# A change to a kernel

A Trainium2 kernel in Tile for eight cores. Each change is traced through the code before it is run; then its result is given, and at the end why.

## The inputs

From the reference program:

~~~python
kernel_name = 'mk_adj_preln_d1_adj_256_335a5b'
_drawn_inputs = setup_float32
def setup_float32(seed: int = 0):
    np.random.seed(seed)
    _w = jnp.asarray
    def _rec_inputs():
        import jax
        import jax.numpy as jnp
        _gk = jax.random.key(0)
        x = -0.000929 + 1 * jax.random.normal(jax.random.fold_in(_gk, 1), (8192, 256), jnp.float32)
        _a = jax.random.bernoulli(jax.random.fold_in(_gk, 2), 0.00390625, (8192, 8192))
        _a = jnp.logical_or(_a, jnp.eye(8192, dtype=bool))
        _af = _a.astype(jnp.float32)
        _af = _af * jax.random.uniform(jax.random.fold_in(_gk, 3), (8192, 8192), jnp.float32, 0.05, 1)
        adj = _af
        return x, adj
    x, adj = _rec_inputs()
    def _L0_gnn_setup():
        import jax, jax.numpy as jnp
        import numpy as np
        N = 4096
        IN = 256
        H = 8
        D = 32
        ALPHA = 0.2
        key = jax.random.key(0)
        ks = jax.random.split(key, 9)
        xav = lambda k, sh: jax.random.normal(k, sh, jnp.float32) * np.float32(np.sqrt(2.0 / (sh[0] + sh[-1])))
        return {'x': jax.random.normal(ks[0], (N, IN), jnp.float32), 'adj_matrix': jax.random.uniform(ks[1], (N, N), jnp.float32), 'W': xav(ks[2], (H * D, IN)), 'We': xav(ks[3], (H, 1)), 'be': jnp.zeros((H,), jnp.float32), 'a_src': xav(ks[4], (H, D)), 'a_dst': xav(ks[5], (H, D)), 'Wr': xav(ks[6], (H * D, IN)), 'br': jnp.zeros((H * D,), jnp.float32)}
    _L0_gnn_all = _L0_gnn_setup()
    _L0_gnn_in = {k: v for k, v in _L0_gnn_all.items() if k in ('W', 'We', 'be', 'a_src', 'a_dst', 'Wr', 'br', )}
    del _L0_gnn_all
    return {
        "x": x,
        "adj": adj,
        "L0_gnn_W": _L0_gnn_in["W"],
        "L0_gnn_We": _L0_gnn_in["We"],
        "L0_gnn_be": _L0_gnn_in["be"],
        "L0_gnn_a_src": _L0_gnn_in["a_src"],
        "L0_gnn_a_dst": _L0_gnn_in["a_dst"],
        "L0_gnn_Wr": _L0_gnn_in["Wr"],
        "L0_gnn_br": _L0_gnn_in["br"],
    }
def setup_float32(seed=0):
    import zlib
    import numpy as np
    out = dict(_drawn_inputs(seed))
    spreads = {'L0_gnn_be': (0.0, 0.8), 'L0_gnn_br': (0.0, 0.1)}
    factors = {'L0_gnn_We': 3.947, 'L0_gnn_a_src': 2.776}
    for name, (base, spread) in spreads.items():
        noise = np.random.default_rng([zlib.crc32(name.encode()), seed]).standard_normal(out[name].shape)
        drawn = base * np.exp(spread * noise) if base else spread * noise
        out[name] = jnp.asarray(drawn.astype(out[name].dtype))
    for name, factor in factors.items():
        out[name] = (out[name] * factor).astype(out[name].dtype)
    return out
def setup_inputs():
    return {k: jnp.asarray(v).astype(jnp.bfloat16) for k, v in setup_float32(0).items()}
~~~

## The kernel

This version passes the check below.

~~~python
import collections
import contextlib
import concourse.bass as bass
from concourse import mybir
BF = mybir.dt.bfloat16
F16 = mybir.dt.float16
F32 = mybir.dt.float32
U32 = mybir.dt.uint32
ACT = mybir.ActivationFunctionType
ALU = mybir.AluOpType
AX = mybir.AxisListType
NCORE = 8
N = 8192
R = N // NCORE
NT = R // 128
F = 256
H = 8
D = 32
FH = F + H
TW = FH
PW = F + 2 * H
NP = 32
GQ = 4
HP = NP // GQ
KR = 36
KL = 40
L = 56
KO = L - KR
CG = KR - KO
NS = NP + KR
NFL = 64 + CG + 2
BIG = 1.0e30
FMIN = 1.17549435e-38
def input_shard_spec():
    return {
        "x": (("core_a", "core_b", "hbm"), None),
        "adj": (("core_a", "core_b", "hbm"), None),
    }
def kernel(tc, ins, outs):
    nc = tc.nc
    x, adj = ins["x"], ins["adj"]
    W, We, be = ins["L0_gnn_W"], ins["L0_gnn_We"], ins["L0_gnn_be"]
    a_src, a_dst = ins["L0_gnn_a_src"], ins["L0_gnn_a_dst"]
    Wr, br = ins["L0_gnn_Wr"], ins["L0_gnn_br"]
    out = outs[0]
    groups = [list(range(NCORE))]
    table = nc.dram_tensor("node_table", [N, TW], BF)
    oall = nc.dram_tensor("out_all", [NT, NCORE, 128, F], BF)
    xrd = nc.dram_tensor("residual", [NT, 128, F], F32)
    lbounce = nc.dram_tensor("lbounce", [NT, 128 * NP], F16)
    adjv = adj[:, :].rearrange("(t p) c -> p t c", p=128)
    outer = contextlib.ExitStack()
    es = contextlib.ExitStack()
    with outer, es:
        cst = outer.enter_context(tc.sbuf_pool(name="cst", bufs=1))
        pad = es.enter_context(tc.sbuf_pool(name="pad", bufs=3))
        pc = es.enter_context(tc.sbuf_pool(name="pc", bufs=2))
        pO = es.enter_context(tc.sbuf_pool(name="pO", bufs=1))
        ET = mybir.EngineType
        with tc.manual_schedule(engines={ET.Pool}):
            ident = cst.tile([128, 128], BF, name="ident")
            nc.gpsimd.memset(ident[:], 0.0)
            nc.gpsimd.affine_select(out=ident[:], in_=ident[:], compare_op=ALU.not_equal, fill=1.0, base=0,
                                    pattern=[[-1, 128]], channel_multiplier=1)
            hmask = cst.tile([128, 2, H], BF, name="hmask")
            nc.gpsimd.memset(hmask[:], 1.0)
            nc.gpsimd.affine_select(out=hmask[:], in_=hmask[:], compare_op=ALU.is_ge, fill=0.0, base=0,
                                    pattern=[[128, 2], [-D, H]], channel_multiplier=1)
            nc.gpsimd.affine_select(out=hmask[:], in_=hmask[:], compare_op=ALU.is_ge, fill=0.0, base=D - 1,
                                    pattern=[[-128, 2], [D, H]], channel_multiplier=-1)
            pks = []
            for hf in range(2):
                pk = cst.tile([128, 4096], U32, name=f"pk{hf}")
                nc.gpsimd.iota(pk[:], pattern=[[1024, 4], [1, 8], [8, 128]], base=hf * 4096, channel_multiplier=0)
                pks.append(pk)
        w_f = cst.tile([128, H], F32, name="w_f")
        id16 = cst.tile([128, 128], F16, name="id16")
        wI = cst.tile([128, H, 128], BF, name="wI")
        w_bf = cst.tile([128, H], BF, name="w_bf")
        nc.scalar.dma_start(out=w_bf[:], in_=We[:, :].rearrange("h o -> o h").to_broadcast([128, H]))
        with tc.manual_schedule(engines={ET.Pool}):
            nc.gpsimd.tensor_copy(w_f[:], w_bf[:])
            nc.gpsimd.tensor_copy(id16[:], ident[:])
            for h in range(H):
                nc.gpsimd.tensor_scalar(wI[:, h, :], ident[:], w_f[:, h:h + 1], None, op0=ALU.mult)
        pcol_i = cst.tile([128, 2], mybir.dt.int32, name="pcol_i")
        nc.gpsimd.iota(pcol_i[:], pattern=[[1, 2]], base=0, channel_multiplier=8)
        pcol = cst.tile([128, 2], F32, name="pcol")
        nc.vector.tensor_copy(pcol[:], pcol_i[:])
        ones1 = cst.tile([1, 128], BF, name="ones1")
        nc.vector.memset(ones1[:], 1.0)
        onec = cst.tile([128, 1], BF, name="onec")
        nc.vector.memset(onec[:], 1.0)
        s_hl = cst.tile([128, NT, 2, H], BF, name="s_hl")
        T = cst.tile([128, NCORE, NT * TW], BF, name="T")
        pD = es.enter_context(tc.sbuf_pool(name="pD", bufs=4))
        early = contextlib.ExitStack()
        pE = early.enter_context(tc.sbuf_pool(name="pE", bufs=8))
        a_early = []
        def load(t, i, pool):
            a_in = pool.tile([128, 2048], BF, name="a_in")
            nc.sync.dma_start(out=a_in[:], in_=adjv[:, t, i * 2048:(i + 1) * 2048])
            return a_in
        lists, gds, jfs, a_next = {}, {}, {}, []
        fl = cst.tile([128, NFL], F32, name="fl")
        nc.gpsimd.memset(fl[:], 0.0)
        def load_piece(t, c):
            a_in = a_next.pop(0) if a_next else pad.tile([128, 1024], BF, name="a_pc")
            nc.sync.dma_start(out=a_in[:], in_=adjv[:, t, c * 1024:(c + 1) * 1024])
            return a_in
        def pack_piece(c, a_in):
            hi = pks[c // 4][:].bitcast(BF).rearrange("p (c two) -> p c two", two=2)[:, :, 1]
            c0 = (c % 4) * 1024
            nc.scalar.activation(hi[:, c0:c0 + 1024], a_in, ACT.Relu)
        def top(s, cands):
            c0 = s % 32 * 128
            nc.vector.max(cands[:, s, :], pks[s // 32][:].bitcast(F32)[:, c0:c0 + 128])
        pend = collections.deque()
        def fill(n):
            for _ in range(min(n, len(pend))):
                pend.popleft()()
        def merge(t, cands):
            sl = pc.tile([128, NP + KL], F32, name="sl", bufs=8)
            res = pc.tile([128, 168], F32, name="res", bufs=1)
            lu = pc.tile([128, NP], U32, name="lu")
            lf = pc.tile([128, NP], F16, name="lf")
            c4 = cands[:].rearrange("p (a b) k -> p a b k", b=2)
            V = nc.vector
            do = pend.append
            do(lambda: V.tensor_tensor(res[:, 0:32], c4[:, :, 0, 0], c4[:, :, 1, 0], op=ALU.min))
            do(lambda: V.tensor_copy(res[:, 32:160].rearrange("p (k s) -> p k s", k=2),
                                     cands[:].rearrange("p s k -> p k s")[:, 1:3, :]))
            do(lambda: V.max(res[:, 160:168], cands[:, :, 3:8]))
            do(lambda: V.tensor_tensor(fl[:, 0:64], fl[:, 0:64], cands[:, :, 7], op=ALU.max))
            do(lambda: V.tensor_tensor(sl[:, 0:NP], c4[:, :, 0, 0], c4[:, :, 1, 0], op=ALU.max))
            def round_max(r):
                return lambda: V.max(sl[:, NP + 8 * r:NP + 8 * r + 8], res[:])
            def round_drop(r):
                return lambda: V.match_replace(res[:], sl[:, NP + 8 * r:NP + 8 * r + 8], res[:], 0.0)
            extra = [
                lambda: V.tensor_scalar(lu[:], sl[:, 0:NP].bitcast(U32), 0x3F9, None, op0=ALU.bitwise_and),
                lambda: V.tensor_copy(lf[:], lu[:]),
                lambda: nc.scalar.dma_start(out=lbounce[t, :].rearrange("(g p s) -> p g s", g=GQ, p=128),
                                            in_=lf[:].rearrange("p (g s) -> p g s", g=GQ)),
            ]
            do(lambda: V.tensor_tensor(fl[:, NFL - 1:NFL], fl[:, NFL - 1:NFL], res[:, 167:168], op=ALU.max))
            for r in range(KL // 8):
                do(round_max(r))
                if r < KL // 8 - 1:
                    if extra:
                        do(extra.pop(0))
                    do(round_drop(r))
            pend.extend(extra)
            if t % 2:
                do(lambda: V.tensor_copy(res[:, 0:KR], sl[:, NP:NS][:, ::-1]))
            do(lambda: V.tensor_tensor(fl[:, 64:65], fl[:, 64:65], sl[:, NP + KR:NP + KR + 1], op=ALU.max))
            if t % 2:
                do(lambda: V.tensor_copy(sl[:, NP:NS], res[:, 0:KR]))
            av = sl[:].bitcast(BF).rearrange("p (k two) -> p k two", two=2)[:, 0:NS, 1]
            lists[t] = (sl, av)
        def gather_rows(idx, n, name, bufs):
            gs = []
            for k0 in range(0, n, n // 2):
                g = pD.tile([128, n // 2, TW], BF, name=name, bufs=bufs)
                for k in range(n // 2):
                    nc.gpsimd.indirect_dma_start(
                        out=g[:, k, :], out_offset=None, in_=table[:, :],
                        in_offset=bass.IndirectOffsetOnAxis(ap=idx[:, k0 + k:k0 + k + 1], axis=0))
                gs.append(g)
            return gs
        def gather_own(idx):
            return gather_rows(idx, KO, "GO", 7)
        def gather_first(sl, av):
            ji = pc.tile([128, KR], U32, name="ji", bufs=8)
            nc.vector.tensor_scalar(ji[:], sl[:, NP:NS].bitcast(U32), 0x1FFF, None, op0=ALU.bitwise_and)
            jf = pc.tile([128, CG], F32, name="jf", bufs=4)
            nc.vector.scalar_tensor_tensor(jf[:], av[:, NP + KO:NS], 0.0, ji[:, KO:KR], op0=ALU.is_gt, op1=ALU.mult)
            return gather_own(ji), jf
        def gather_rest(slB, avB, avA, jfA):
            ji = pc.tile([128, KR], U32, name="ji", bufs=8)
            nc.vector.tensor_scalar(ji[:], slB[:, NP:NS].bitcast(U32), 0x1FFF, None, op0=ALU.bitwise_and)
            jf = pc.tile([128, CG], F32, name="jf", bufs=4)
            nc.vector.scalar_tensor_tensor(jf[:], avB[:, NP:NP + CG], 0.0, ji[:, 0:CG], op0=ALU.is_gt, op1=ALU.mult)
            nc.vector.tensor_tensor(jf[:], jf[:], jfA[:], op=ALU.add)
            idx = pc.tile([128, CG], U32, name="idx", bufs=4)
            nc.vector.tensor_scalar(idx[:], jf[:], float(N - 1), None, op0=ALU.min)
            ov = pc.tile([128, CG], F32, name="ov", bufs=1)
            nc.vector.scalar_tensor_tensor(ov[:], avA[:, NP + KO:NS], 0.0, avB[:, NP:NP + CG], op0=ALU.is_gt, op1=ALU.mult)
            nc.vector.tensor_tensor(fl[:, 65:65 + CG], fl[:, 65:65 + CG], ov[:], op=ALU.max)
            return [gather_rows(idx, CG, "GS", 4), gather_own(ji[:, CG:KR])]
        def finish_prep(t, cands):
            merge(t, cands)
            def gathers():
                u = t // 2
                if t % 2 == 0:
                    g0, jfs[u] = gather_first(*lists[t])
                    gds[u] = [g0]
                else:
                    gds[u] += gather_rest(*lists[t], lists[t - 1][1], jfs[u])
            pend.append(gathers)
        def new_cands():
            return pc.tile([128, 64, 8], F32, name="cands", bufs=1)
        ms = es.enter_context(tc.manual_schedule(engines={ET.DVE, ET.Activation, ET.PE}))
        with tc.sbuf_pool(name="pa", bufs=1) as pa, tc.sbuf_pool(name="pa2", bufs=3) as pa2, \
                tc.psum_pool(name="ppa", bufs=2) as ppa:
            tb = pa.tile([128, NT, TW], BF, name="tb")
            xs = pa.tile([128, NT, F], BF, name="xs")
            xv = x[:, :].rearrange("(t p) f -> p t f", p=128)
            nc.sync.dma_start(out=xs[:, 0:4, :], in_=xv[:, 0:4, :])
            nc.sync.dma_start(out=xs[:, 4:8, :], in_=xv[:, 4:8, :])
            af = pa.tile([128, 2, 2], BF, name="af")
            nc.scalar.dma_start(out=af[:, 0, :], in_=a_dst[:, :].rearrange("(c q) d -> (q d) c", c=2))
            nc.scalar.dma_start(out=af[:, 1, :], in_=a_src[:, :].rearrange("(c q) d -> (q d) c", c=2))
            w_nat = pa.tile([128, 2, F], BF, name="w_nat")
            nc.sync.dma_start(out=w_nat[:], in_=W[:, :].rearrange("(c p) k -> p c k", p=128))
            brow = pa.tile([1, PW + F], BF, name="brow")
            nc.vector.memset(brow[:], 0.0)
            nc.scalar.dma_start(out=brow[:, FH:PW], in_=be[:].unsqueeze(0))
            nc.scalar.dma_start(out=brow[:, PW:PW + F], in_=br[:].unsqueeze(0))
            wr_nat = pa.tile([128, 2, F], BF, name="wr_nat")
            nc.scalar.dma_start(out=wr_nat[:], in_=Wr[:, :].rearrange("(c p) k -> p c k", p=128))
            a_early = [load(i // 4, i % 4, pE) for i in range(8)]
            mv = pa.tile([128, NT, 2], F32, name="mv")
            sd = pa.tile([128, NT], F32, name="sd")
            rs = pa.tile([128, NT], F32, name="rs")
            nb = pa.tile([128, NT], F32, name="nb")
            def stats(ts):
                sts = [pa2.tile([128, 6], F32, name="st", bufs=4) for _ in ts]
                for t, st in zip(ts, sts):
                    nc.vector.bn_stats(st[:], xs[:, t, :])
                for t, st in zip(ts, sts):
                    nc.vector.bn_aggr(mv[:, t, :], st[:])
            def deviation(qs):
                nc.vector.tensor_scalar(sd[:, qs], mv[:, qs, 1], 1e-5, None, op0=ALU.add)
                nc.scalar.activation(sd[:, qs], sd[:, qs], ACT.Sqrt)
            def scales(qs):
                nc.vector.reciprocal(rs[:, qs], sd[:, qs])
                nc.vector.scalar_tensor_tensor(nb[:, qs], mv[:, qs, 0], -1.0, rs[:, qs], op0=ALU.mult, op1=ALU.mult)
            wT = pa.tile([128, 2, PW + F], BF, name="wT")
            def weights(src, off):
                for kc in range(2):
                    pt = ppa.tile([128, 2, 128], BF, name="pt")
                    for oc in range(2):
                        nc.tensor.transpose(pt[:, oc, :], src[:, oc, kc * 128:(kc + 1) * 128], ident[:])
                    nc.vector.tensor_copy(wT[:, kc, off:off + F], pt[:].rearrange("p c k -> p (c k)"))
                    if off == 0:
                        pw = ppa.tile([128, 2 * H], F32, name="psc")
                        for oc in range(2):
                            nc.tensor.matmul(pw[:], w_nat[:, oc, kc * 128:(kc + 1) * 128],
                                             ablk[:, oc, :, :].rearrange("p j h -> p (j h)"),
                                             start=oc == 0, stop=oc == 1)
                        nc.vector.tensor_copy(wT[:, kc, F:F + 2 * H], pw[:])
            yT = pa.tile([128, NT, 2, 128], BF, name="yT")
            tabv = table[:, :].rearrange("(r p t) c -> r p t c", r=NCORE, p=128)
            HT = NT // 2
            incs, pts, phs = [], {}, {}
            pieces = collections.deque((t, c) for t in range(2) for c in range(8))
            early_cands = new_cands()
            segs = collections.deque(range(64))
            def early_pack():
                if pieces:
                    t, c = pieces.popleft()
                    pack_piece(c, a_early[4 * t + c // 2][:, c % 2 * 1024:c % 2 * 1024 + 1024])
            def early_top(n):
                for _ in range(min(n, len(segs))):
                    top(segs.popleft(), early_cands)
            def scaled_rows(t):
                y = pa2.tile([128, F], BF, name="y")
                nc.vector.tensor_scalar(y[:], xs[:, t, :], rs[:, t:t + 1], nb[:, t:t + 1], op0=ALU.mult, op1=ALU.add)
                pts[t] = ppa.tile([128, 2, 128], BF, name="pt")
                for kc in range(2):
                    nc.tensor.transpose(pts[t][:, kc, :], y[:, kc * 128:(kc + 1) * 128], ident[:])
            def project(t):
                nc.vector.tensor_scalar(yT[:, t, :, :], pts.pop(t)[:], 0.0, None, op0=ALU.max)
                ph = ppa.tile([128, F], F32, name="ph")
                psc = ppa.tile([128, 2 * H], F32, name="psc")
                phs[t] = ph, psc
                for kc in range(2):
                    nc.tensor.matmul(ph[:], yT[:, t, kc, :], wT[:, kc, 0:F], start=kc == 0, stop=kc == 1)
                for kc in range(2):
                    nc.tensor.matmul(psc[:], yT[:, t, kc, :], wT[:, kc, F:PW], start=kc == 0, stop=False)
                nc.tensor.matmul(psc[:], ones1[:], brow[:, F:PW], start=False, stop=True)
            def rows_out(t):
                ph, psc = phs.pop(t)
                nc.scalar.copy(tb[:, t, 0:F], ph[:])
                nc.vector.tensor_scalar(tb[:, t, F:FH].bitcast(F16), psc[:, 0:H], -6.0e4, 6.0e4, op0=ALU.max, op1=ALU.min)
                nc.vector.tensor_copy(s_hl[:, t, 0, :], psc[:, H:2 * H])
                early_top(1)
                nc.vector.tensor_tensor(s_hl[:, t, 1, :], psc[:, H:2 * H], s_hl[:, t, 0, :], op=ALU.subtract)
                if t % HT == HT - 1:
                    incs.append(cc.remote_dma_broadcast_einops(
                        tabv[:, :, t + 1 - HT:t + 1, :].rearrange("r p t c -> r p (t c)"),
                        tb[:, t + 1 - HT:t + 1, :].rearrange("p t c -> p (t c)"),
                        remote_sem=rv, repeat="R p f -> S R p f"))
            lo, hi = slice(0, 4), slice(4, 8)
            stats(range(4))
            deviation(lo)
            stats(range(4, 8))
            deviation(hi)
            ablk = pa.tile([128, 2, 2, H], BF, name="ablk")
            for j in range(2):
                nc.vector.tensor_tensor(ablk[:, :, j, :], hmask[:], af[:, j, :].unsqueeze(2).to_broadcast([128, 2, H]),
                                        op=ALU.mult)
            weights(w_nat, 0)
            scales(lo)
            scales(hi)
            scaled_rows(0)
            scaled_rows(1)
            early_pack()
            with tc.collective(replica_groups=groups, shared_outs=[table[:, :]], sems=1) as cc:
                (rv,) = cc.sems
                for t in range(NT):
                    project(t)
                    if t + 2 < NT:
                        scaled_rows(t + 2)
                    early_top(1)
                    if t > 0:
                        rows_out(t - 1)
                    early_top(1)
                    early_pack()
                rows_out(NT - 1)
                cc.wait_inc(rv, sum(incs), acquire=[table[:, :]])
            early_top(2)
            weights(wr_nat, PW)
            xq = pa.tile([128, NT, F], F32, name="xq")
            a_next += [pad.tile([128, 1024], BF, name="a_pc") for _ in range(3)]
            for t in range(NT):
                pr = ppa.tile([128, F], F32, name="ph")
                for kc in range(2):
                    nc.tensor.matmul(pr[:], yT[:, t, kc, :], wT[:, kc, PW:PW + F], start=kc == 0, stop=False)
                nc.tensor.matmul(pr[:], ident[:], xs[:, t, :], start=False, stop=False)
                nc.tensor.matmul(pr[:], ones1[:], brow[:, PW:PW + F], start=False, stop=True)
                nc.scalar.copy(xq[:, t, :], pr[:])
            nc.scalar.dma_start(out=xrd[:, :, :].rearrange("t p f -> p t f"), in_=xq[:])
            for a_in in a_next:
                nc.scalar.copy(a_in[:, 0:1], xq[:, NT - 1, 0:1])
        early_top(64)
        finish_prep(0, early_cands)
        for _ in range(4):
            early_pack()
        fill(5)
        early_cands = new_cands()
        segs += range(64)
        while pend:
            fill(1)
            early_top(1)
            if len(segs) % 8 == 0:
                early_pack()
        while segs:
            early_top(1)
            if len(segs) % 8 == 0:
                early_pack()
        finish_prep(1, early_cands)
        fill(5)
        early.close()
        SPLIT = ((0, NP), (NP, NS))
        def empty_slots(t):
            mk = pc.tile([128, NS], BF, name="mk")
            nc.vector.tensor_scalar(mk[:], lists[t][1], 0.0, -BIG, op0=ALU.is_le, op1=ALU.mult)
            return mk
        def score0(t, b, mk):
            av = lists[t][1]
            k0, k1 = SPLIT[b]
            n = k1 - k0
            zp = psZ.tile([128, n, H], F32, name=f"zp{b}")
            nc.tensor.matmul(zp[:], ident[:], mk[:, k0:k1].unsqueeze(2).to_broadcast([128, n, H]), start=True, stop=False)
            for q in range(2):
                nc.tensor.matmul(zp[:], ident[:], s_hl[:, t, q, :].unsqueeze(1).to_broadcast([128, n, H]),
                                 start=False, stop=False)
            for h in range(H):
                nc.tensor.matmul(zp[:, :, h], wI[:, h, :], av[:, k0:k1], start=False, stop=False)
            return zp
        def add_target(zp, run):
            g, n, z0 = run
            b = int(z0 >= NP)
            k = z0 - SPLIT[b][0]
            nc.tensor.matmul(zp[:, k:k + n, :], id16[:], g[:, 0:n, F:FH].bitcast(F16), start=False,
                             stop=z0 + n == SPLIT[b][1])
        def onehot_masks(t, hf):
            n = 128 * NP // 2
            bc = pB.tile([128, n], F16, name="bc")
            nc.sync.dma_start(out=bc[:], in_=lbounce[t, hf * n:(hf + 1) * n].unsqueeze(0).to_broadcast([128, n]))
            oh = pB.tile([128, 2, n], BF, name="oh")
            for b in range(2):
                nc.vector.tensor_scalar(oh[:, b, :], bc[:], pcol[:, b:b + 1], None, op0=ALU.is_equal)
            return oh
        FIRST_PK = (NT - 2) * GQ + 1
        def onehot_rows(t, oh, g):
            p = t * GQ + g
            if p < FIRST_PK:
                G = pG.tile([128, HP, TW], BF, name="G")[:]
            elif p < FIRST_PK + 6:
                v = pks[(p - FIRST_PK) // 3][:].bitcast(BF)
                k0 = (p - FIRST_PK) % 3 * HP * TW
                G = v[:, k0:k0 + HP * TW].rearrange("p (s c) -> p s c", c=TW)
            else:
                G = pG.tile([128, HP, TW], BF, name="G")[:]
            ohv = oh[:].rearrange("p b (g e s) -> p b g e s", g=GQ // 2, s=HP)
            for s2 in range(HP // 2):
                pg = psG.tile([128, 2, 512], F32, name="pg")
                for q in range(2):
                    s = 2 * s2 + q
                    for b in range(2):
                        blk = 2 * (g * HP + s) + b
                        nc.tensor.matmul(pg[:, q, 0:TW], ohv[:, b, g % (GQ // 2), :, s],
                                         T[:, blk // NT, (blk % NT) * TW:(blk % NT + 1) * TW],
                                         start=b == 0, stop=b == 1)
                nc.scalar.copy(G[:, 2 * s2:2 * s2 + 2, :], pg[:, :, 0:TW])
            return G
        def new_z():
            return pc.tile([128, NS, H], F32, name="z", bufs=1)
        def leaky(z, zp, b):
            k0, k1 = SPLIT[b]
            nc.vector.tensor_tensor(z[:, k0:k1, :], z[:, k0:k1, :], zp[:], op=ALU.max)
        def scaled(z, zp, b):
            k0, k1 = SPLIT[b]
            nc.scalar.activation(z[:, k0:k1, :], zp[:], ACT.Copy, scale=0.2)
        def exps(z, P2, k0, k1, nm, l2):
            nc.vector.tensor_reduce(nm, z[:, k0:k1, :].rearrange("p k h -> p h k"), axis=AX.X, op=ALU.max, negate=True)
            for h in range(H):
                nc.scalar.activation(P2[:, k0:k1, h, :], z[:, k0:k1, h].unsqueeze(2).to_broadcast([128, k1 - k0, 2]),
                                     ACT.Exp, bias=nm[:, h:h + 1], accum_out=l2[:, h:h + 1])
        def new_weights():
            P2 = pc.tile([128, NS, H, 2], BF, name="P2")
            nm = pc.tile([128, 2, H], F32, name="nm", bufs=3)
            l2 = pc.tile([128, 2, H], F32, name="l2", bufs=3)
            return P2, nm, l2
        def weigh(P2, acc, run, shared, first=0, end=NS, later=False):
            g, n, z0 = run
            p2 = P2[:, z0:z0 + n, :, :]
            if shared is None:
                dst = g
            else:
                dst = shared
            v = lambda ap: ap[:, 0:n, 0:F].rearrange("p k (h d two) -> p k h d two", h=H, two=2)
            nc.vector.tensor_tensor(v(dst[:]), v(g[:]), p2.unsqueeze(3).to_broadcast([128, n, H, D // 2, 2]), op=ALU.mult)
            def add():
                for k in range(n):
                    nc.tensor.matmul(acc, ident[:], dst[:, k, 0:F], start=z0 + k == first, stop=z0 + k == end - 1)
            if later:
                return add
            add()
        def joint(nm, l2):
            nM = pc.tile([128, H], F32, name="nM", bufs=1)
            cw = pc.tile([128, 2, H], F32, name="cw")
            lc = pc.tile([128, 2, H], F32, name="lc", bufs=1)
            ls = pc.tile([128, H], F32, name="ls", bufs=1)
            two = lambda v: v[:].unsqueeze(1).to_broadcast([128, 2, H])
            return [
                lambda: nc.vector.tensor_tensor(nM[:], nm[:, 0, :], nm[:, 1, :], op=ALU.min),
                lambda: nc.vector.tensor_tensor(cw[:], two(nM), nm[:], op=ALU.subtract),
                lambda: nc.scalar.activation(cw[:], cw[:], ACT.Exp),
                lambda: nc.vector.tensor_tensor(lc[:], l2[:], cw[:], op=ALU.mult),
                lambda: nc.vector.tensor_tensor(ls[:], lc[:, 0, :], lc[:, 1, :], op=ALU.add),
                lambda: nc.vector.reciprocal(ls[:], ls[:]),
                lambda: nc.vector.tensor_tensor(cw[:], cw[:], two(ls), op=ALU.mult),
            ], cw
        def by_head(dst, acc, w):
            nc.vector.scalar_tensor_tensor(dst.rearrange("p (h d) -> p h d", h=H),
                                           acc.rearrange("p (h d) -> p h d", h=H), 2.0,
                                           w.unsqueeze(2).to_broadcast([128, H, D]), op0=ALU.mult, op1=ALU.mult)
        def normalize(t, accs, xr, l2, cw=None):
            o1 = pO.tile([128, F], F32, name="o1")
            if cw is None:
                rl = pc.tile([128, H], F32, name="rl")
                nc.vector.reciprocal(rl[:], l2[:, 0, :])
                by_head(o1[:], accs[0], rl[:])
            else:
                by_head(o1[:], accs[0], cw[:, 0, :])
                nc.vector.tensor_tensor(xr[:], xr[:], o1[:], op=ALU.add)
                by_head(o1[:], accs[1], cw[:, 1, :])
            ot = pO.tile([128, F], BF, name="ot", bufs=2)
            nc.vector.tensor_tensor(ot[:], o1[:], xr[:], op=ALU.add)
            with tc.collective(replica_groups=groups, shared_outs=[oall[t, :, :, :]], sems=1) as cc:
                (rv,) = cc.sems
                inc = cc.remote_dma_broadcast_einops(oall[t, :, :, :], ot[:], remote_sem=rv, repeat="R p f -> S R p f")
                cc.wait_inc(rv, inc, acquire=[oall[t, :, :, :]])
        def store(t, queue=nc.sync):
            queue.dma_start(out=out[:, :].rearrange("(r t p) f -> t r p f", r=NCORE, p=128)[t, :, :, :],
                              in_=oall[t, :, :, :])
        pG = es.enter_context(tc.sbuf_pool(name="pG", bufs=9))
        pB = es.enter_context(tc.sbuf_pool(name="pB", bufs=2))
        psG = es.enter_context(tc.psum_pool(name="psG", bufs=2))
        psA = es.enter_context(tc.psum_pool(name="psA", bufs=2))
        psZ = es.enter_context(tc.psum_pool(name="psZ", bufs=1))
        def first_rows(t):
            ohs = [onehot_masks(t, 0), onehot_masks(t, 1)]
            return [onehot_rows(t, ohs[g * 2 // GQ], g) for g in range(GQ)]
        def load_T(r):
            nc.sync.dma_start(out=T[:, r, :], in_=table[r * R:(r + 1) * R, :].rearrange("(p t) c -> p (t c)", p=128))
        todo = [(t, i) for t in range(2, NT) for i in range(4)]
        loads = collections.deque()
        state = {"load": 0, "pack": 0, "top": 0}
        def next_load():
            k = state["load"]
            if k < 2 * len(todo):
                loads.append(load_piece(todo[k // 2][0], k % 8))
                state["load"] += 1
        def next_pack():
            k = state["pack"]
            if k < 2 * len(todo):
                pack_piece(k % 8, loads.popleft()[:])
                state["pack"] += 1
                next_load()
        def next_top():
            k = state["top"]
            if k < len(todo):
                t, i = todo[k]
                if i == 0:
                    fill(5)
                    state["cands"] = new_cands()
                for q in range(16):
                    top(16 * i + q, state["cands"])
                    fill(1)
                state["top"] += 1
                next_pack()
                next_pack()
                if i == 3:
                    finish_prep(t, state["cands"])
        for _ in range(3):
            next_load()
        for i in range(6):
            next_pack()
            load_T(i)
        load_T(6)
        load_T(7)
        for i in range(4):
            next_top()
        fill(len(pend))
        mk = empty_slots(0)
        zps = [score0(0, b, mk) for b in range(2)]
        G = {0: first_rows(0)}
        row_queue = collections.deque((t, g) for t in range(1, NT) for g in range(GQ))
        halves = {}
        def produce(n):
            ps = [row_queue.popleft() for _ in range(n)]
            for t, g in ps:
                if g % (GQ // 2) == 0:
                    halves[t, g * 2 // GQ] = onehot_masks(t, g * 2 // GQ)
            for t, g in ps:
                G.setdefault(t, []).append(onehot_rows(t, halves[t, g * 2 // GQ], g))
        for i in range(4):
            next_top()
        fill(len(pend))
        own = ((KO // 2, KO // 2, CG // 2, CG // 2), (CG // 2, CG // 2, KO // 2, KO // 2))
        def slots(t):
            far = gds[t // 2][t % 2] + gds[t // 2][t % 2 + 1]
            return [(g, HP, HP * i) for i, g in enumerate(G[t])] + [(g, n, NP + z0) for g, n, z0 in zip(far, own[t % 2], (0, own[t % 2][0], 2 * own[t % 2][0], KR - own[t % 2][3]))]
        runs = slots(0)
        for run in runs:
            add_target(zps[int(run[2] >= NP)], run)
        z = new_z()
        for b in range(2):
            scaled(z, zps[b], b)
            leaky(z, zps[b], b)
        wts = new_weights()
        exps(z, wts[0], 0, NS, wts[1][:, 0, :], wts[2][:, 0, :])
        mk = empty_slots(1)
        zps = [score0(1, b, mk) for b in range(2)]
        prev = None
        quota = [4, 4, 3, 3, 2, 0, 0, 0]
        def open_tile(t):
            xr = pO.tile([128, F], F32, name="xr", bufs=2)
            nc.sync.dma_start(out=xr[:], in_=xrd[t, :, :])
            if t > 1:
                store(t - 2)
            return xr, psA.tile([128, 2, F], F32, name="acc")
        for t in range(NT - 3):
            xr, acc = open_tile(t)
            apart = [runs[i - GQ][0] if t % 2 == 0 and i >= GQ + 2 else None for i in range(len(runs))]
            P2 = wts[0]
            w = lambda i: weigh(P2, acc[:, 0, :], runs[i], apart[i])
            tops = quota[t]
            most = 2
            if t == NT - 4:
                most = 3
                while tops > 0:
                    next_top()
                    tops -= 1
            produce(3)
            if tops > 0:
                next_top()
            fill(most)
            w(0)
            produce(1)
            nruns = slots(t + 1)
            fill(most)
            w(1)
            fill(most)
            if prev is not None:
                normalize(*prev)
            if tops > 1:
                next_top()
            fill(most)
            w(2)
            for run in nruns[:GQ]:
                add_target(zps[0], run)
            fill(most)
            w(3)
            fill(most)
            nz = new_z()
            scaled(nz, zps[0], 0)
            for run in nruns[GQ:]:
                add_target(zps[1], run)
            scaled(nz, zps[1], 1)
            if tops > 2:
                next_top()
            fill(most)
            if tops > 3:
                next_top()
            fill(most)
            w(4)
            fill(most)
            if t < 2:
                produce(1)
            w(5)
            leaky(nz, zps[0], 0)
            fill(most - 1)
            leaky(nz, zps[1], 1)
            fill(most - 1)
            prev = (t, [acc[:, 0, :]], xr, wts[2])
            wts = new_weights()
            exps(nz, wts[0], 0, NS, wts[1][:, 0, :], wts[2][:, 0, :])
            fill(most)
            w(6)
            fill(most)
            w(7)
            runs = nruns
            fill(len(pend))
            if t == 4:
                marks = mark(tc, fl, groups, cst)
            mk = empty_slots(t + 2)
            zps = [score0(t + 2, b, mk) for b in range(2)]
        def far_scores(nz, zp, w, parts):
            for run in parts:
                add_target(zp, run)
            scaled(nz, zp, 1)
            leaky(nz, zp, 1)
            exps(nz, w[0], NP, NS, w[1][:, 1, :], w[2][:, 1, :])
        tA, tB, tC = NT - 3, NT - 2, NT - 1
        xr, acc = open_tile(tA)
        P2 = wts[0]
        w = lambda i, later=False: weigh(P2, acc[:, 0, :], runs[i], None, later=later)
        produce(1)
        w(0)
        produce(1)
        w(1)
        produce(1)
        normalize(*prev)
        w(2)
        nruns = slots(tB)
        for run in nruns[:GQ]:
            add_target(zps[0], run)
        nz = new_z()
        scaled(nz, zps[0], 0)
        produce(1)
        w(3)
        w(4)
        w(5)
        adds = [w(6, True), w(7, True)]
        for run in nruns[GQ:]:
            add_target(zps[1], run)
        scaled(nz, zps[1], 1)
        adds.pop(0)()
        adds.pop(0)()
        for b in range(2):
            leaky(nz, zps[b], b)
        prev = (tA, [acc[:, 0, :]], xr, wts[2])
        wts = new_weights()
        exps(nz, wts[0], 0, NS, wts[1][:, 0, :], wts[2][:, 0, :])
        mk = empty_slots(tC)
        zps = [score0(tC, b, mk) for b in range(2)]
        xr, acc = open_tile(tB)
        runs, P2 = nruns, wts[0]
        w = lambda i, later=False: weigh(P2, acc[:, 0, :], runs[i], runs[i - GQ][0] if i >= GQ + 2 else None, later=later)
        produce(1)
        w(0)
        produce(1)
        nruns = slots(tC)
        w(1)
        for run in nruns[:GQ]:
            add_target(zps[0], run)
        normalize(*prev)
        w(2)
        nz = new_z()
        scaled(nz, zps[0], 0)
        w(3)
        w(4)
        wtsB, wts = wts, new_weights()
        leaky(nz, zps[0], 0)
        exps(nz, wts[0], 0, NP, wts[1][:, 0, :], wts[2][:, 0, :])
        w(5)
        w(6)
        w(7)
        prev = (tB, [acc[:, 0, :]], xr, wtsB[2])
        for run in nruns[GQ:]:
            add_target(zps[1], run)
        scaled(nz, zps[1], 1)
        leaky(nz, zps[1], 1)
        exps(nz, wts[0], NP, NS, wts[1][:, 1, :], wts[2][:, 1, :])
        runs = nruns
        xr, acc = open_tile(tC)
        P2, nm, l2 = wts
        last = psG.tile([128, 2, 512], F32, name="pg")
        accs = [acc[:, 0, :], last[:, 0, 0:F]]
        for i in range(GQ):
            weigh(P2, accs[0], runs[i], None, 0, NP)
            if i == 1:
                normalize(*prev)
        steps, cw = joint(nm, l2)
        for i in range(GQ, 8):
            weigh(P2, accs[1], runs[i], None, NP, NS)
            for _ in range(3):
                if steps:
                    steps.pop(0)()
            if i == 6:
                store(NT - 2, nc.scalar)
            if i == 5:
                pf = mark_matmul(tc, marks, onec, psG)
        normalize(tC, accs, xr, l2, cw)
        total = mark_sum(tc, pf, cst)
        store(NT - 1, nc.scalar)
        es.close()
        over = nc.values_load(total[0:1, 0:1], min_val=0, max_val=1 << 20)
        with tc.If(over > 0):
            with tc.sbuf_pool(name="again", bufs=1) as again, tc.psum_pool(name="agp", bufs=1) as agp:
                full = recount(tc, adj, fl, again)
                total2 = mark_sum(tc, mark_matmul(tc, mark(tc, full, groups, again), onec, agp), again)
                over2 = nc.values_load(total2[0:1, 0:1], min_val=0, max_val=1 << 20)
            with tc.If(over2 > 0):
                dense(tc, adj, out, T, ident, id16, wI, s_hl, xrd, groups)
def mark(tc, fl, groups, pool):
    nc = tc.nc
    fm = pool.tile([128, 1], F32, name="fm")
    nc.vector.tensor_reduce(fm[:], fl[:], axis=AX.X, op=ALU.max)
    fb = pool.tile([128, 2], BF, name="fb")
    nc.vector.tensor_scalar(fb[:], fm[:].to_broadcast([128, 2]), FMIN, None, op0=ALU.is_ge)
    fa = pool.tile([128, NCORE, 2], BF, name="fa")
    with tc.collective(replica_groups=groups, shared_outs=[fa[:]], sems=1) as cc:
        (rv,) = cc.sems
        inc = cc.remote_dma_broadcast_einops(fa[:], fb[:], remote_sem=rv, repeat="R p f -> S p R f")
        cc.wait_inc(rv, inc, acquire=[fa[:]])
    return fa
def mark_matmul(tc, fa, onec, psum):
    pf = psum.tile([128, 2, 512], F32, name="pg")
    tc.nc.tensor.matmul(pf[0:1, 0, 0:NCORE], onec[:], fa[:, :, 0], start=True, stop=True)
    return pf
def mark_sum(tc, pf, pool):
    nc = tc.nc
    fs = pool.tile([1, 1], F32, name="fs")
    nc.vector.tensor_reduce(fs[:], pf[0:1, 0, 0:NCORE], axis=AX.X, op=ALU.add)
    fi = pool.tile([1, 1], mybir.dt.int32, name="fi")
    nc.vector.tensor_copy(fi[:], fs[:])
    return fi
def recount(tc, adj, fl, pool):
    nc = tc.nc
    fx = pool.tile([128, NFL], F32, name="fx")
    nc.vector.tensor_copy(fx[:, 64:NFL], fl[:, 64:NFL])
    nc.vector.memset(fx[:, 0:64], 0.0)
    with tc.For_i(0, NT, 1) as i:
        a = pool.tile([128, 64, 128], BF, name="a")
        nc.sync.dma_start(out=a[:].rearrange("p s c -> p (s c)"), in_=adj[bass.ds(i * 128, 128), :])
        nc.vector.tensor_scalar(a[:], a[:], 0.0, None, op0=ALU.is_gt)
        n = pool.tile([128, 64], F32, name="n")
        nc.vector.tensor_reduce(n[:], a[:], axis=AX.X, op=ALU.add)
        nc.vector.scalar_tensor_tensor(fx[:, 0:64], n[:], 8.5, fx[:, 0:64], op0=ALU.is_gt, op1=ALU.max)
    return fx
def dense(tc, adj, out, T, ident, id16, wI, s_hl, xrd, groups):
    nc = tc.nc
    sd = nc.dram_tensor("source_scores", [NT, 128, 2 * H], BF)
    rows = nc.dram_tensor("rows", [NT, 128, F], BF)
    rall = nc.dram_tensor("rows_all", [NCORE, 128, NT * F], BF)
    nc.sync.dma_start(out=sd[:, :, :].rearrange("t p c -> p t c"), in_=s_hl[:].rearrange("p t q h -> p t (q h)"))
    with tc.sbuf_pool(name="big", bufs=1) as big, tc.sbuf_pool(name="sm", bufs=2) as sm:
        with tc.psum_pool(name="dz", bufs=2) as dz, tc.psum_pool(name="dt", bufs=2) as dt, \
                tc.psum_pool(name="da", bufs=2) as da:
            with tc.For_i(0, NT, 1) as i:
                a = big.tile([128, N], BF, name="a")
                nc.sync.dma_start(out=a[:], in_=adj[bass.ds(i * 128, 128), :])
                st = sm.tile([128, 2, H], BF, name="st")
                nc.sync.dma_start(out=st[:], in_=sd[bass.ds(i, 1), :, :].rearrange("o p (q h) -> (o p) q h", q=2))
                xr = sm.tile([128, F], F32, name="xr")
                nc.sync.dma_start(out=xr[:], in_=xrd[bass.ds(i, 1), :, :].rearrange("o p f -> (o p) f"))
                mk = big.tile([128, N], BF, name="mk")
                nc.vector.tensor_scalar(mk[:], a[:], 0.0, -BIG, op0=ALU.is_le, op1=ALU.mult)
                ot = sm.tile([128, F], BF, name="ot")
                for h in range(H):
                    z = big.tile([128, N], F32, name="z")
                    for c in range(N // 512):
                        cs = slice(c * 512, c * 512 + 512)
                        zp = dz.tile([128, 512], F32, name="zp")
                        nc.tensor.matmul(zp[:], ident[:], mk[:, cs], start=True, stop=False)
                        nc.tensor.matmul(zp[:], wI[:, h, :], a[:, cs], start=False, stop=False)
                        for q in range(2):
                            nc.tensor.matmul(zp[:], ident[:], st[:, q, h:h + 1].to_broadcast([128, 512]),
                                             start=False, stop=False)
                        for b in range(4):
                            blk = 4 * c + b
                            k = (blk % NT) * TW + F + h
                            nc.tensor.matmul(zp[:, b * 128:b * 128 + 128],
                                             T[:, blk // NT, k:k + 1].bitcast(F16).to_broadcast([128, 128]), id16[:],
                                             start=False, stop=b == 3)
                        nc.scalar.activation(z[:, cs], zp[:], ACT.Copy, scale=0.2)
                        nc.vector.tensor_tensor(z[:, cs], z[:, cs], zp[:], op=ALU.max)
                    nm = sm.tile([128, 1], F32, name="nm")
                    nc.vector.tensor_reduce(nm[:], z[:], axis=AX.X, op=ALU.max, negate=True)
                    l = sm.tile([128, 1], F32, name="l")
                    P = big.tile([128, N], BF, name="P")
                    nc.scalar.activation(P[:], z[:], ACT.Exp, bias=nm[:], accum_out=l[:])
                    acc = da.tile([128, D], F32, name="acc")
                    for c in range(N // 512):
                        pt = dt.tile([128, 4, 128], BF, name="pt")
                        for b in range(4):
                            nc.tensor.transpose(pt[:, b, :], P[:, (4 * c + b) * 128:(4 * c + b + 1) * 128], ident[:])
                        PT = sm.tile([128, 4, 128], BF, name="PT")
                        nc.scalar.copy(PT[:], pt[:])
                        for b in range(4):
                            blk = 4 * c + b
                            k = (blk % NT) * TW + h * D
                            nc.tensor.matmul(acc[:], PT[:, b, :], T[:, blk // NT, k:k + D],
                                             start=blk == 0, stop=blk == N // 128 - 1)
                    rl = sm.tile([128, 1], F32, name="rl")
                    nc.vector.reciprocal(rl[:], l[:])
                    nc.vector.scalar_tensor_tensor(ot[:, h * D:h * D + D], acc[:], rl[:], xr[:, h * D:h * D + D],
                                                   op0=ALU.mult, op1=ALU.add)
                nc.sync.dma_start(out=rows[bass.ds(i, 1), :, :].rearrange("o p f -> (o p) f"), in_=ot[:])
        every = big.tile([128, NT, F], BF, name="every")
        nc.sync.dma_start(out=every[:], in_=rows[:, :, :].rearrange("t p f -> p t f"))
        with tc.collective(replica_groups=groups, shared_outs=[rall[:, :, :]], sems=1) as cc:
            (rv,) = cc.sems
            inc = cc.remote_dma_broadcast_einops(rall[:, :, :], every[:].rearrange("p t f -> p (t f)"), remote_sem=rv,
                                                 repeat="R p f -> S R p f")
            cc.wait_inc(rv, inc, acquire=[rall[:, :, :]])
        for r in range(NCORE):
            nc.sync.dma_start(out=out[r * R:(r + 1) * R, :].rearrange("(t p) f -> p t f", p=128),
                              in_=rall[r, :, :].rearrange("p (t f) -> p t f", t=NT))
~~~

## The check

Each version is built for the chip and then run in the instruction-level simulator with its race detector on. The run must end, and the outputs must be finite and agree with the reference within bounds. A version can fail by a data race, a semaphore race, a deadlock, NaN or inf, wrong values, a read of memory that it has not written, or a refusal by the build. The simulator fills memory that was never written with NaN and refuses most reads of bytes that still belong to an earlier tile. Tile gives a tile its slot at its first write; tiles of one tag take their slots in the order in which the code first writes them, while other ready work may be reordered; a deadlock over slots is found when the kernel is built.

## Change 1, to the kernel above

~~~diff
--- before.py
+++ after.py
@@ -572,12 +572,13 @@
             w = lambda i: weigh(P2, acc[:, 0, :], runs[i], apart[i])
             tops = quota[t]
             most = 2
+            lead = t == NT - 5
+            produce(2 if lead else 3)
             if t == NT - 4:
                 most = 3
                 while tops > 0:
                     next_top()
                     tops -= 1
-            produce(3)
             if tops > 0:
                 next_top()
             fill(most)
@@ -586,6 +587,8 @@
             nruns = slots(t + 1)
             fill(most)
             w(1)
+            if lead:
+                produce(1)
             fill(most)
             if prev is not None:
                 normalize(*prev)
@@ -611,7 +614,7 @@
             fill(most)
             w(4)
             fill(most)
-            if t < 2:
+            if t < NT - 4:
                 produce(1)
             w(5)
             leaky(nz, zps[0], 0)
@@ -641,39 +644,35 @@
         xr, acc = open_tile(tA)
         P2 = wts[0]
         w = lambda i, later=False: weigh(P2, acc[:, 0, :], runs[i], None, later=later)
-        produce(1)
-        w(0)
-        produce(1)
-        w(1)
-        produce(1)
-        normalize(*prev)
-        w(2)
         nruns = slots(tB)
         for run in nruns[:GQ]:
             add_target(zps[0], run)
+        w(0)
+        w(1)
+        produce(2)
+        normalize(*prev)
         nz = new_z()
         scaled(nz, zps[0], 0)
-        produce(1)
+        w(2)
         w(3)
-        w(4)
-        w(5)
-        adds = [w(6, True), w(7, True)]
         for run in nruns[GQ:]:
             add_target(zps[1], run)
         scaled(nz, zps[1], 1)
-        adds.pop(0)()
-        adds.pop(0)()
+        w(4)
+        w(5)
         for b in range(2):
             leaky(nz, zps[b], b)
-        prev = (tA, [acc[:, 0, :]], xr, wts[2])
-        wts = new_weights()
+        wtsA, wts = wts, new_weights()
         exps(nz, wts[0], 0, NS, wts[1][:, 0, :], wts[2][:, 0, :])
+        produce(1)
+        w(6)
+        w(7)
+        prev = (tA, [acc[:, 0, :]], xr, wtsA[2])
         mk = empty_slots(tC)
         zps = [score0(tC, b, mk) for b in range(2)]
         xr, acc = open_tile(tB)
         runs, P2 = nruns, wts[0]
         w = lambda i, later=False: weigh(P2, acc[:, 0, :], runs[i], runs[i - GQ][0] if i >= GQ + 2 else None, later=later)
-        produce(1)
         w(0)
         produce(1)
         nruns = slots(tC)
@@ -690,12 +689,12 @@
         leaky(nz, zps[0], 0)
         exps(nz, wts[0], 0, NP, wts[1][:, 0, :], wts[2][:, 0, :])
         w(5)
+        for run in nruns[GQ:]:
+            add_target(zps[1], run)
+        scaled(nz, zps[1], 1)
         w(6)
         w(7)
         prev = (tB, [acc[:, 0, :]], xr, wtsB[2])
-        for run in nruns[GQ:]:
-            add_target(zps[1], run)
-        scaled(nz, zps[1], 1)
         leaky(nz, zps[1], 1)
         exps(nz, wts[0], NP, NS, wts[1][:, 1, :], wts[2][:, 1, :])
         runs = nruns
~~~

### Trace

1. The hunks in order:
   - Main loop head: `lead = t == NT - 5` (t=3). The first `produce` becomes 2 for t=3 and 3 otherwise, and it moves ahead of the `next_top` loop at t=4. It touches tags G, bc, oh, pg and the `pks` views.
   - After `w(1)`: an extra `produce(1)` at t=3.
   - Before `w(5)`: `produce(1)` now runs for t<4 instead of t<2.
   - tA (tile 5): near `add_target`s come first; far ones come before `w(4)`; `exps` comes before `w(6)`; `produce` is 2+1 instead of four singles. Touches zp0/zp1, z, P2, l2, GO, GS.
   - tB (tile 6): the first `produce(1)` is dropped; the far `add_target`s and `scaled` precede `w(6)`.

2. Does the queue still hold enough entries, and does it empty? `row_queue` has 7·4 = 28. New counts: t=0: 3+1+1=5; t=1: 5; t=2: 5; t=3: 2+1+1+1=5; t=4: 3+1=4; sum 24. tA: 2+1, giving 27. tB: 1, giving 28. No pop hits an empty queue, and none is left over.

3. Does each `slots(t+1)` see four G rows? Entries taken by then: t=0: 4 (need 4); t=1: 9 (8); t=2: 14 (12); t=3: 15+2+1=18 (16); t=4: 24 (20). `slots(tB)`, now at the start of tA, needs 24 and has 24. `slots(tC)` follows the last `produce(1)` and has 28. Exact where it matters.

4. Entry i has p = i+3. p<25 and p=31 go to pG, which has `bufs=9`; p=25..30 go into `pks`. Can a `nc.scalar.copy` into G wait for a slot whose last reader is issued later? For even t, `apart` keeps G[t][2] and G[t][3] alive to `w(6)` and `w(7)`. Live sets:
   - t=0: p0-3, then p4-6 (7). After w(0), p7 (7). After w(1), p8 (7). End: p4-8.
   - t=1: p9-11 (8). After w(0), p12 (8). After w(1)-w(3), p13 (6). End: p8-13.
   - t=2: p14-16 (9). After w(0), p17 (9). After w(1), p10-17 remain; the new p18 makes 9. End: p12-18 (7).
   - t=3: p19, p20 (9). After w(0), p21 (9). After w(1), the lead p22: p14-22 (9). After w(3), p16-22, then p23 (8).
   - t=4: p24 makes p16-24 (9). p25-27 go to `pks`.
   - p31 arrives in tB after `w(0)` freed p24 and all of tile 5 is gone.

   The count reaches 9 often but never 10. Each release sits earlier in the written order of DVE and PE, so no cycle forms here.

5. At t=4 `produce(3)` now precedes two `next_top` calls. Entries 21-23 are p=24, 25, 26, and p=25, 26 overwrite `pks[0]`. Do the later tops still read it? Tops done before t=4: 4+4 initially plus 4+4+3+3 = 22, so k=22, 23 remain, which is tile 7 with i=2, 3. They call `top(16 * i + q)`, s=32..63, and `pks[s // 32]` is `pks[1]`. The last reader of `pks[0]` is k=21, at t=3. Packs: 6 initial plus 2 per top reaches the 48 cap at k=20, so no pack remains for either buffer. p=27 is also `pks[0]`. p=28-30 in `pks[1]` are written in tA, after all tops. The overwrite destroys only spent data; Tile orders the write after those earlier reads.

6. Is `lbounce[t]` written before an earlier `onehot_masks` reads it? Tile 4's prep ends at k=11 (t=0) and it is first read for p16 at t=2. Tile 5's prep ends at k=15 (t=1); p20 comes at t=3. Tile 6's prep ends at k=19, the first top of t=3; its DMA is in `pend`, drained by the end of t=3, and p24 comes at t=4. Tile 7's is drained by the end of t=4, and p28 is in tA. Every write precedes its read in the code, so the dependency is recorded.

7. oh and bc have two buffers. A `produce` call emits its masks first. t=3: p19 uses half (4,1), and (5,0) replaces (4,0), finished by p17. p22 makes (5,1), replacing (4,1), finished by p19. t=4: (6,0) and (6,1) replace (5,0) and (5,1), finished by p21 and p23. tA: `produce(2)` needs only (7,0), then (7,1) serves p30 and p31. Never three halves live.

8. In tA the far `add_target`s of tile 6 now come before `w(4)` and `w(5)` of tile 5, which release the GS tiles of pair 2. Does the Pool gather for pair 3 need them? GS has 4 buffers: pair 2 and pair 3 are 2+2. Pair 1 was released by tile 3. GO has 7: tile 5's two, tile 6's two, tile 7's two make 6. PE therefore waits for gathers that can run. In tB, far tile 7 needs GO of tile 7 beside GO of tile 6, also within 7.

9. Weights: `exps` of tile 6 writes a new P2 while `w(6)` and `w(7)` still read tile 5's. P2 has two buffers and tile 4's was finished by t=4's `w(7)`. In tB the third P2 takes tile 5's, finished before tB. The lambda reads `P2`, `runs` and `acc` late, but all three are rebound only after `w(7)`. `wtsA[2]` is the correct sum for tile 5; l2 has three buffers.

10. PSUM and z: zp0 and zp1 have one buffer each. `score0(tC, ...)` follows both `leaky` calls. The single z is rewritten in tB after tA's `exps`. acc: `normalize(*prev)` for tile 4 precedes tile 6's first write. zp, acc and pg are separate tiles, hence separate banks, so interleaved accumulation groups keep their written-bits; `first_mm`, as the Trainium skill's PSUM page says, clears only its own bank.

11. Does the early far `add_target` in tB meet changed bytes? It reads columns `F:FH`; `weigh` writes `0:F`, and tile 6's `w(6)`, `w(7)` write into G rows rather than the shared GS. Target scores stay intact.

12. The riskiest access is the copy of p=25, 26 into `pks[0]` ahead of t=4's tops; `pks[s // 32]` with s≥32 closes it. Next are the nine-of-nine G slots, closed by the count. No fault found; the forecast is that it passes.

Verdict before the run: it passes the check (chance of passing: 91 in 100).

### Result

The version passed the check.

## Why change 1 passed

A near version deadlocked:

~~~text
concourse.bass_interp.DeadlockException: Deadlock detected!
Tile a_pc_2902 (needed by I-2903, InstDMACopy from kernel.py::109) is waiting for a slot of tag 'a_pc' (without tag= or offset=, a tile's tag is its name) of pool 'pad' (bufs=3); all of that tag's slots are held by a_pc_2638, a_pc_2686, a_pc_2689.
Tile G_2860 (needed by I-2866, InstTensorCopy from kernel.py::408) is waiting for a slot of tag 'G' (without tag= or offset=, a tile's tag is its name) of pool 'pG' (bufs=9); all of that tag's slots are held by G_2062, G_2218, G_2467, G_2492, G_2517, G_2574, G_2707, G_2810, G_2835.
[cut]
~~~

From that version to this one:

~~~diff
--- before.py
+++ after.py
@@ -573,5 +573,6 @@
             tops = quota[t]
             most = 2
-            produce(3)
+            lead = t == NT - 5
+            produce(2 if lead else 3)
             if t == NT - 4:
                 most = 3
@@ -587,4 +588,6 @@
             fill(most)
             w(1)
+            if lead:
+                produce(1)
             fill(most)
             if prev is not None:
~~~

The tightest place is tag G of `pG`, with `bufs=9`. The loop now also runs `produce(1)` before `w(5)` at t=2, so tile 3 starts with seven live G tiles: p12 to p18. At t=3 `produce(2 if lead else 3)` adds p19 and p20, which makes nine. p21 comes only from `produce(1)` after `w(0)` has released p12, and the `lead` call makes p22 after `w(1)` has released p13.

The near version calls `produce(3)` there, so p21 would be a tenth tile before `w(0)`. The message fits that count: nine G tiles are held, and G_2860 waits at I-2866, an `InstTensorCopy`, likely the `nc.scalar.copy` into p21. By count and order of the names, G_2062 is likely p12.

The order is fixed by `manual_schedule` for DVE, Activation and PE. That copy stands ahead of the packs on Activation, and p21's matmuls need `pg` buffers (two) freed by such copies, ahead of `w(0)`'s adds on PE. So p12 is never released. The a_pc wait likely follows: the packs that free those tiles queue behind the blocked copy. The rule comes from the code's order and `bufs=9`, with the message confirming it.

On a chip. No chip run of this version is shown, and a pass in the simulator leaves that open.

The trace in hindsight. The forecast was right, and for the right cause. Step 4 decided it: its "t=3: p19, p20 (9). After w(0), p21 (9)" and "never 10" recount correctly, as do 7 live tiles after t=2, 9 after the `lead` call and 8 after p23. Steps 2 and 3 recount to 28 entries, with 18 of 16 needed at t=3 and 24 at `slots(tB)`. Step 5's 22 tops before t=4 and the cap of 48 packs at k=20 hold.

The pass settles, for the checker, the doubts about GO and GS, the early overwrite of `pks[0]`, and the moved `add_target` and `exps` calls. No step rested on left-out lines.

To carry over. When a change produces tiles earlier or adds a produce call under a fixed engine order, count the live tiles of that tag at each call against `bufs`, carrying the total over from the previous trip. Check that each release needed stands before the call in written order on every engine involved.
